# A change to a kernel

A Trainium2 kernel in Tile for eight cores. Each change is traced through the code before it is run; then its result is given, and at the end why.

## The reference

~~~python
import numpy as np
import jax
import jax.numpy as jnp
def _softmax(x, axis=-1):
    return jax.nn.softmax(x, axis=axis)
def _gelu(x):
    return jax.nn.gelu(x, approximate=True)
def _silu(x):
    return jax.nn.silu(x)
def _sigmoid(x):
    return jax.nn.sigmoid(x)
def _layernorm(x, axis=-1, eps=1e-05):
    m = jnp.mean(x, axis=axis, keepdims=True)
    v = jnp.var(x, axis=axis, keepdims=True)
    return (x - m) / jnp.sqrt(v + eps)
def _scatter_add(tgt, idx, src, axis=0):
    return tgt.at[idx].add(src)
def _segment_sum(src, seg, n):
    return jax.ops.segment_sum(src, seg, n)
kernel_name = 'mk_seq_preln_d1_jaxref_r8_90b794'
def setup_float32(seed: int=0):
    np.random.seed(seed)
    _w = jnp.asarray
    def _L0_attn_setup():
        import jax, jax.numpy as jnp
        import numpy as np
        N_HEAD = 16
        PAGE_SIZE = 32
        ROPE_THETA = 10000.0
        def _rope_tables(T, D, dtype):
            inv = 1.0 / ROPE_THETA ** (np.arange(0, D, 2, dtype=np.float32) / D)
            ang = np.outer(np.arange(T, dtype=np.float32), inv)
            return (jnp.asarray(np.cos(ang), dtype), jnp.asarray(np.sin(ang), dtype))
        def _apply_rope(x, cos, sin):
            x1 = x[..., 0::2]
            x2 = x[..., 1::2]
            c = cos[None, :, None, :]
            s = sin[None, :, None, :]
            out = jnp.stack([x1 * c - x2 * s, x1 * s + x2 * c], axis=-1)
            return out.reshape(x.shape)
        key = jax.random.key(0)
        ks = jax.random.split(key, 6)
        B, T, E = (2, 256, 128)
        L = E // 2
        sc = lambda fan: 1.0 / np.sqrt(fan)
        return {'x': jax.random.normal(ks[0], (B, T, E), jnp.float32), 'wq': jax.random.normal(ks[1], (E, E), jnp.float32) * sc(E), 'w_down': jax.random.normal(ks[2], (E, L), jnp.float32) * sc(E), 'wk_up': jax.random.normal(ks[3], (L, E), jnp.float32) * sc(L), 'wv_up': jax.random.normal(ks[4], (L, E), jnp.float32) * sc(L), 'wo': jax.random.normal(ks[5], (E, E), jnp.float32) * sc(E)}
    _L0_attn_in = _L0_attn_setup()
    def _L0_ffn_setup():
        import jax, jax.numpy as jnp
        import numpy as np
        E = 8
        K = 2
        D = 128
        F = 512
        FS = 256
        B, S = (2, 128)
        key = jax.random.key(0)
        ks = jax.random.split(key, 8)
        scale = jnp.float32(0.02)
        return {'x': jax.random.normal(ks[0], (B, S, D), jnp.float32), 'gate_w': jax.random.normal(ks[1], (E, D), jnp.float32) * scale, 'gate_k': jax.random.normal(ks[2], (E, D, F), jnp.float32) * scale, 'up_k': jax.random.normal(ks[3], (E, D, F), jnp.float32) * scale, 'down_k': jax.random.normal(ks[4], (E, F, D), jnp.float32) * scale, 'sh_gate': jax.random.normal(ks[5], (D, FS), jnp.float32) * scale, 'sh_up': jax.random.normal(ks[6], (D, FS), jnp.float32) * scale, 'sh_down': jax.random.normal(ks[7], (FS, D), jnp.float32) * scale}
    _L0_ffn_in = _L0_ffn_setup()
    _d = {'L0_attn_x': _L0_attn_in['x'], 'L0_attn_wq': _L0_attn_in['wq'], 'L0_attn_w_down': _L0_attn_in['w_down'], 'L0_attn_wk_up': _L0_attn_in['wk_up'], 'L0_attn_wv_up': _L0_attn_in['wv_up'], 'L0_attn_wo': _L0_attn_in['wo'], 'L0_ffn_gate_w': _L0_ffn_in['gate_w'], 'L0_ffn_gate_k': _L0_ffn_in['gate_k'], 'L0_ffn_up_k': _L0_ffn_in['up_k'], 'L0_ffn_down_k': _L0_ffn_in['down_k'], 'L0_ffn_sh_gate': _L0_ffn_in['sh_gate'], 'L0_ffn_sh_up': _L0_ffn_in['sh_up'], 'L0_ffn_sh_down': _L0_ffn_in['sh_down']}
    _x0 = _d['L0_attn_x']
    _d['L0_attn_x'] = jax.random.normal(jax.random.fold_in(jax.random.key(0), 1), (4, 1024, 128), dtype=_x0.dtype)
    del _x0
    return _d
def reference_float32(L0_attn_x, L0_attn_wq, L0_attn_w_down, L0_attn_wk_up, L0_attn_wv_up, L0_attn_wo, L0_ffn_gate_w, L0_ffn_gate_k, L0_ffn_up_k, L0_ffn_down_k, L0_ffn_sh_gate, L0_ffn_sh_up, L0_ffn_sh_down):
    def _L0_attn_ref(x, wq, w_down, wk_up, wv_up, wo):
        import jax, jax.numpy as jnp
        import numpy as np
        N_HEAD = 16
        PAGE_SIZE = 32
        ROPE_THETA = 10000.0
        def _rope_tables(T, D, dtype):
            inv = 1.0 / ROPE_THETA ** (np.arange(0, D, 2, dtype=np.float32) / D)
            ang = np.outer(np.arange(T, dtype=np.float32), inv)
            return (jnp.asarray(np.cos(ang), dtype), jnp.asarray(np.sin(ang), dtype))
        def _apply_rope(x, cos, sin):
            x1 = x[..., 0::2]
            x2 = x[..., 1::2]
            c = cos[None, :, None, :]
            s = sin[None, :, None, :]
            out = jnp.stack([x1 * c - x2 * s, x1 * s + x2 * c], axis=-1)
            return out.reshape(x.shape)
        B, T, E = x.shape
        H = N_HEAD
        D = E // H
        q = (x @ wq).reshape(B, T, H, D)
        lat = x @ w_down
        k = (lat @ wk_up).reshape(B, T, H, D)
        v = (lat @ wv_up).reshape(B, T, H, D)
        cos, sin = _rope_tables(T, D, x.dtype)
        q = _apply_rope(q, cos, sin)
        k = _apply_rope(k, cos, sin)
        scale = 1.0 / jnp.sqrt(jnp.asarray(D, x.dtype))
        scores = jnp.einsum('bqhd,bkhd->bhqk', q, k) * scale
        pages = jnp.arange(T) // PAGE_SIZE
        allowed = pages[None, :] <= pages[:, None]
        scores = jnp.where(allowed[None, None], scores, jnp.finfo(scores.dtype).min)
        attn = jax.nn.softmax(scores, axis=-1)
        out = jnp.einsum('bhqk,bkhd->bqhd', attn, v).reshape(B, T, E)
        return out @ wo
    def _L0_ffn_ref(x, gate_w, gate_k, up_k, down_k, sh_gate, sh_up, sh_down):
        import jax, jax.numpy as jnp
        import numpy as np
        E = 8
        K = 2
        D = 128
        F = 512
        FS = 256
        B, S = (2, 128)
        b, s, d = x.shape
        xt = x.reshape(-1, d)
        logits = xt @ gate_w.T
        scores = jax.nn.softmax(logits, axis=-1)
        topk_w, topk_i = jax.lax.top_k(scores, K)
        combine = (jax.nn.one_hot(topk_i, E, dtype=xt.dtype) * topk_w[..., None]).sum(axis=1)
        g = jnp.einsum('nd,edf->enf', xt, gate_k)
        u = jnp.einsum('nd,edf->enf', xt, up_k)
        a = jax.nn.silu(g) * u
        eo = jnp.einsum('enf,efd->end', a, down_k)
        y = jnp.einsum('end,ne->nd', eo, combine)
        shared = jax.nn.silu(xt @ sh_gate) * (xt @ sh_up) @ sh_down
        return (y + shared).reshape(b, s, d)
    x = L0_attn_x
    x = x + _L0_attn_ref(_layernorm(x, axis=-1), L0_attn_wq, L0_attn_w_down, L0_attn_wk_up, L0_attn_wv_up, L0_attn_wo)
    x = x + _L0_ffn_ref(_layernorm(x, axis=-1), L0_ffn_gate_w, L0_ffn_gate_k, L0_ffn_up_k, L0_ffn_down_k, L0_ffn_sh_gate, L0_ffn_sh_up, L0_ffn_sh_down)
    return x
_drawn_inputs = setup_float32
def setup_float32(seed=0):
    import zlib
    import numpy as np
    out = dict(_drawn_inputs(seed))
    spreads = {}
    factors = {'L0_ffn_gate_w': 8.0,
     'L0_ffn_gate_k': 8.0,
     'L0_ffn_up_k': 8.0,
     'L0_ffn_down_k': 8.0,
     'L0_ffn_sh_gate': 6.953,
     'L0_ffn_sh_up': 6.86,
     'L0_ffn_sh_down': 6.874}
    for name, (base, spread) in spreads.items():
        noise = np.random.default_rng([zlib.crc32(name.encode()), seed]).standard_normal(out[name].shape)
        drawn = base * np.exp(spread * noise) if base else spread * noise
        out[name] = jnp.asarray(drawn.astype(out[name].dtype))
    for name, factor in factors.items():
        out[name] = (out[name] * factor).astype(out[name].dtype)
    return out
def setup_inputs():
    return {k: jnp.asarray(v).astype(jnp.bfloat16) for k, v in setup_float32(0).items()}
def reference(**inputs):
    out = reference_float32(**{k: v.astype(jnp.float32) for k, v in inputs.items()})
    return jax.tree.map(lambda v: v.astype(jnp.bfloat16), out)
~~~

## The kernel

This version passes the check below.

~~~python
import numpy as np
import ml_dtypes
from contextlib import ExitStack
from concourse import mybir, bass
BF = mybir.dt.bfloat16
F32 = mybir.dt.float32
I32 = mybir.dt.int32
ACT = mybir.ActivationFunctionType
ALU = mybir.AluOpType
AX = mybir.AxisListType
B, T, E, H, D = 4, 1024, 128, 16, 8
NE, F, FS = 8, 512, 256
EPS = 1e-5
SCALE = float(1.0 / np.sqrt(D))
SAFE = 70.0
def _guard_tabs():
    e = np.arange(128)
    hb = (e[:, None] // 8 == e[None, :] // 8).astype(np.float32)
    q, key = np.arange(128)[:, None], np.arange(256)[None, :]
    nm = np.where(key // 32 <= q // 16, 0.0, -1e30)
    return np.concatenate([hb, nm, np.ones((128, 1))], axis=1).astype(np.float32)
def input_shard_spec():
    return {"L0_attn_x": (("core_a", "core_b"), None, None)}
def _rope():
    inv = 1.0 / 10000.0 ** (np.arange(0, D, 2, dtype=np.float32) / D)
    ang = np.outer(np.arange(T, dtype=np.float32), inv)
    e = np.arange(E)
    cos = np.cos(ang)[:, (e % D) // 2].T
    sin = np.sin(ang)[:, (e % D) // 2].T * np.where(e % 2 == 0, -1.0, 1.0)[:, None]
    return np.stack([cos, sin], axis=1).astype(ml_dtypes.bfloat16)
def _consts():
    c = np.zeros((128, 320), np.float32)
    c[:, 0:128] = np.eye(128)
    key, q = np.arange(128)[:, None], np.arange(64)[None, :]
    c[:, 128:192] = (key // 32) <= (q // 16)
    c[:, 192:256] = c[:, 128:192]
    for h in range(16):
        c[8 * h:8 * h + 8, 256 + h] = 1.0
    return c.astype(ml_dtypes.bfloat16)
def kernel(tc, ins, outs):
    nc = tc.nc
    x, out = ins["L0_attn_x"], outs[0]
    wq, wd = ins["L0_attn_wq"], ins["L0_attn_w_down"]
    wk, wv, wo = ins["L0_attn_wk_up"], ins["L0_attn_wv_up"], ins["L0_attn_wo"]
    gw, gk, uk, dk = ins["L0_ffn_gate_w"], ins["L0_ffn_gate_k"], ins["L0_ffn_up_k"], ins["L0_ffn_down_k"]
    sg, su, sd = ins["L0_ffn_sh_gate"], ins["L0_ffn_sh_up"], ins["L0_ffn_sh_down"]
    ropek_d = nc.inline_tensor(_rope(), name="ropek_tab")
    cst_d = nc.inline_tensor(_consts(), name="cst_tab")
    gt_d = nc.inline_tensor(_guard_tabs(), name="guard_tab")
    id32_d = nc.inline_tensor(np.eye(128, dtype=np.float32), name="id32_tab")
    with tc.sbuf_pool(name="w", bufs=1) as W, tc.sbuf_pool(name="wk", bufs=2) as K, \
            tc.psum_pool(name="ps", bufs=1) as PS, ExitStack() as stack:
        PA = stack.enter_context(tc.psum_pool(name="pa", bufs=1))
        def ps2(name, dtype=F32, shape=None):
            return PA.tile(shape or [128, 1024], dtype, tag="s", bufs=2, name=name)
        def psp(name, dtype=F32, shape=None):
            return PA.tile(shape or [128, 512], dtype, tag="p", bufs=1, name=name)
        def pst(name, dtype=F32, shape=None):
            return PS.tile(shape or [128, 512], dtype, tag="t", bufs=1, name=name)
        epst = W.tile([128, 1], F32, name="epst")
        nc.vector.memset(epst[:], EPS)
        zt = W.tile([128, 512], BF, name="zt")
        nc.vector.memset(zt[:], 0.0)
        wsq = W.tile([128, 1], F32, name="wsq")
        s2_pe = nc.tensor.snap((nc.tensor.partition_id() & 1) * 2)
        s2_dv = nc.vector.snap((nc.vector.partition_id() & 1) * 2)
        xt = W.tile([128, 2, 4, E], BF, name="xt")
        xr = x[0].rearrange("(hh p i) e -> hh p (i e)", i=4, hh=2)
        nc.sync.dma_start(out=xt[:, 0].rearrange("p i e -> p (i e)"), in_=xr[0])
        cst = W.tile([128, 320], BF, name="cst")
        nc.scalar.dma_start(out=cst[:], in_=cst_d[:])
        wd_s = W.tile([E, 64], BF, name="wd_s")
        nc.scalar.dma_start(out=wd_s[:], in_=wd[:])
        nc.sync.dma_start(out=xt[:, 1].rearrange("p i e -> p (i e)"), in_=xr[1])
        wkv_s = W.tile([64, 2, E], BF, name="wkv_s")
        nc.sync.dma_start(out=wkv_s[:, 0], in_=wk[:])
        nc.sync.dma_start(out=wkv_s[:, 1], in_=wv[:])
        nc.scalar.activation(wsq[:], epst[:], ACT.Sqrt, bias=epst[:])
        wq2 = W.tile([E, 2, E], BF, name="wq2")
        nc.sync.dma_start(out=wq2[:, 0], in_=wq[:])
        ropek = W.tile([128, 2, T], BF, name="ropek")
        nc.sync.dma_start(out=ropek[:, :, 0:512], in_=ropek_d[:, :, 0:512])
        nc.sync.dma_start(out=ropek[:, :, 512:], in_=ropek_d[:, :, 512:])
        ropeq = ropek[:].rearrange("e a (r i) -> e a r i", i=4)
        wo_s = W.tile([E, E], BF, name="wo_s")
        nc.sync.dma_start(out=wo_s[:], in_=wo[:])
        id32 = W.tile([128, 128], F32, name="id32")
        nc.sync.dma_start(out=id32[:], in_=id32_d[:])
        gtab = W.tile([128, 385], F32, name="gtab")
        nc.sync.dma_start(out=gtab[:], in_=gt_d[:])
        gw_s = W.tile([NE, E], BF, name="gw_s")
        nc.sync.dma_start(out=gw_s[:], in_=gw[:])
        sgu_s = W.tile([E, 2, FS], BF, name="sgu_s")
        nc.sync.dma_start(out=sgu_s[:, 0], in_=sg[:])
        nc.sync.dma_start(out=sgu_s[:, 1], in_=su[:])
        sd_s = W.tile([128, 2, E], BF, name="sd_s")
        nc.sync.dma_start(out=sd_s[:], in_=sd[:].rearrange("(p c) d -> p c d", c=2))
        gk_s = W.tile([E, NE, F], BF, name="gk_s")
        uk_s = W.tile([E, NE, F], BF, name="uk_s")
        dk_s = W.tile([128, NE, 4, E], BF, name="dk_s")
        for e0 in range(0, NE, 4):
            nc.sync.dma_start(out=gk_s[:, e0:e0 + 4], in_=gk[e0:e0 + 4].rearrange("n d f -> d n f"))
            nc.sync.dma_start(out=uk_s[:, e0:e0 + 4], in_=uk[e0:e0 + 4].rearrange("n d f -> d n f"))
            nc.sync.dma_start(out=dk_s[:, e0:e0 + 4], in_=dk[e0:e0 + 4].rearrange("n (p c) d -> p n c d", c=4))
        ident = cst[:, 0:128]
        dmask = cst[:, 128:256]
        hm = W.tile([128, H], F32, name="hm")
        nc.gpsimd.tensor_copy(out=hm[:], in_=cst[:, 256:272])
        va = W.tile([128, 8, H, 9], BF, name="va")
        nc.gpsimd.memset(va[:, :, :, 8:9], 1.0)
        warm = ps2("warm")
        nc.tensor.matmul(warm[:, 0:256], lhsT=zt[:, 0:128], rhs=zt[:, bass.ds(s2_pe, 256)], start=True, stop=True)
        for m in range(2):
            nc.tensor.matmul(warm[:, 512 * m:512 * m + 512], lhsT=zt[:, 0:128], rhs=zt[:], start=True, stop=True)
        wdv = W.tile([128, 1], BF, name="wdv")
        nc.vector.tensor_copy(out=wdv[:], in_=zt[:, bass.ds(s2_dv, 1)])
        def swap_pairs(eng, dst, src):
            d3 = dst.rearrange("k (n two) -> k n two", two=2)
            s3 = src.rearrange("k (n two) -> k n two", two=2)
            for a in range(2):
                if eng is nc.scalar:
                    eng.copy(out=d3[:, :, a], in_=s3[:, :, 1 - a])
                else:
                    eng.tensor_copy(out=d3[:, :, a], in_=s3[:, :, 1 - a])
        swap_pairs(nc.gpsimd, wq2[:, 1], wq2[:, 0])
        mv = W.tile([128, 2, 4, 2], F32, name="mv")
        rs = W.tile([128, 2, 4], F32, name="rs")
        xn = W.tile([128, 2, 4, E], BF, name="xn")
        xnT = W.tile([E, 256, 4], BF, name="xnT")
        xnf = xnT[:].rearrange("e p i -> e (p i)")
        wex = W.tile([128, 1], F32, name="wex")
        st = W.tile([128, 2, 4, 6], F32, name="st")
        def bn_stats(hh, i):
            nc.vector.bn_stats(out=st[:, hh, i], in_=xt[:, hh, i])
        def bn_aggr(hh):
            for i in range(4):
                nc.vector.bn_aggr(out=mv[:, hh, i], in_=st[:, hh, i])
        nb1 = W.tile([128, 2], F32, name="nb1")
        def ln1_norm(hh, i, eng):
            rsc = rs[:, hh, i:i + 1]
            if eng is nc.scalar:
                eng.activation(xn[:, hh, i], xt[:, hh, i], ACT.Identity, scale=rsc, bias=nb1[:, i:i + 1])
            else:
                eng.tensor_scalar(out=xn[:, hh, i], in0=xt[:, hh, i], scalar1=mv[:, hh, i, 0:1], scalar2=rsc,
                                  op0=ALU.subtract, op1=ALU.mult)
        def ln1_transpose(hh, g, ps):
            pt = ps("pt", BF, [128, 1024])
            ptv = pt[:, 0:256].rearrange("e (i p) -> e i p", i=2)
            for i in range(2):
                nc.tensor.transpose(ptv[:, i], xn[:, hh, 2 * g + i], ident)
            return ptv
        def ln1_evac(hh, g, ptv, eng):
            xh = xnf[:, 512 * hh:512 * hh + 512].rearrange("e (p i) -> e p i", i=4)[:, :, 2 * g:2 * g + 2]
            if eng is nc.scalar:
                eng.copy(out=xh, in_=ptv.rearrange("e i p -> e p i"))
            else:
                eng.tensor_copy(out=xh, in_=ptv.rearrange("e i p -> e p i"))
        qm = W.tile([128, 2, H, 256], BF, name="qm")
        qT = W.tile([128, 512], BF, name="qT")
        kT = W.tile([128, T], BF, name="kT")
        def proj_q_mm(hf, ps):
            q_ps = ps("q_ps")
            for a in range(2):
                nc.tensor.matmul(q_ps[:, 256 * a:256 * a + 256], lhsT=wq2[:, a],
                                 rhs=xnT[:, 128 * hf:128 * hf + 128, bass.ds(s2_pe, 2)], start=True, stop=True)
            return q_ps
        def proj_q_mult(hf, q_ps):
            tmp = K.tile([128, 2, 256], BF, name="rtmp")
            nc.vector.tensor_tensor(out=tmp[:].rearrange("e a (r j) -> e a r j", j=2),
                                    in0=q_ps[:, 0:512].rearrange("e (a r j) -> e a r j", a=2, j=2),
                                    in1=ropeq[:, :, 128 * hf:128 * hf + 128, bass.ds(s2_dv, 2)], op=ALU.mult)
            return tmp
        def proj_q_add(hf, tmp):
            nc.vector.tensor_tensor(out=qT[:, 256 * hf:256 * hf + 256], in0=tmp[:, 0], in1=tmp[:, 1], op=ALU.add)
        def proj_q(hf, ps):
            proj_q_add(hf, proj_q_mult(hf, proj_q_mm(hf, ps)))
        def mask_q(hf, h, eng):
            dst, src, sc = qm[:, hf, h], qT[:, 256 * hf:256 * hf + 256], hm[:, h:h + 1]
            if eng is nc.scalar:
                nc.scalar.activation(dst, src, ACT.Copy, scale=sc)
            else:
                eng.tensor_scalar_mul(dst, src, sc)
        def proj_k_mm(lo, n, ps):
            k_ps = ps("k_ps")
            for a in range(2):
                nc.tensor.matmul(k_ps[:, n * a:n * a + n], lhsT=wk2[:, a], rhs=xnf[:, lo:lo + n], start=True, stop=True)
            return k_ps
        def proj_k_mult(lo, n, k_ps):
            tmp = K.tile([128, 2, n], BF, name=f"rtmp{n}")
            nc.vector.tensor_tensor(out=tmp[:], in0=k_ps[:, 0:2 * n].rearrange("e (a n) -> e a n", a=2),
                                    in1=ropek[:, :, lo:lo + n], op=ALU.mult)
            return tmp
        def proj_k_add(lo, n, tmp):
            nc.vector.tensor_tensor(out=kT[:, lo:lo + n], in0=tmp[:, 0], in1=tmp[:, 1], op=ALU.add)
        def proj_k(lo, n, ps):
            proj_k_add(lo, n, proj_k_mult(lo, n, proj_k_mm(lo, n, ps)))
        def proj_v(c, ps):
            v_ps = ps("v_ps")
            for t in (2 * c, 2 * c + 1):
                nc.tensor.matmul(v_ps[:, 128 * (t % 2):128 * (t % 2) + 128], lhsT=xnf[:, 128 * t:128 * t + 128], rhs=wvc[:],
                                 start=True, stop=True)
            nc.vector.tensor_copy(out=va[:, 2 * c:2 * c + 2, :, 0:8],
                                  in_=v_ps[:, 0:256].rearrange("k (t h d) -> k t h d", t=2, d=8))
        last_pe = [None]
        def after_last(gen):
            with tc.issue_after(last_pe[0].ins):
                return next(gen, None)
        def emit_scores(hf, o_ps, pieces):
            s_ps = ps2("s_ps")
            off = 0
            locs = []
            for (pair, t) in pieces:
                q0 = max(0, 64 * t - 256 * hf)
                n = 256 - q0
                for b in range(2):
                    nc.tensor.matmul(s_ps[:, 512 * b + off:512 * b + off + n], lhsT=kT[:, 128 * t:128 * t + 128],
                                     rhs=qm[:, hf, 2 * pair + b, q0:256], start=True, stop=True)
                locs.append((pair, t, off, q0, n))
                off += n
            p_sb = K.tile([128, 2, 512], BF, name="p_sb", bufs=6)
            nc.scalar.activation(p_sb[:, :, 0:off], s_ps[:].rearrange("k (b n) -> k b n", b=2)[:, :, 0:off], ACT.Exp, scale=SCALE)
            def mask():
                dst = [(o, n) for (pair, t, o, q0, n) in locs if t >= 4 * hf]
                if dst:
                    if len(dst) == 4 and dst[1][0] != 128:
                        pd = p_sb[:].rearrange("k b (c n) -> k b c n", n=256)[:, :, :, 0:128]
                        md = dmask
                    else:
                        step = dst[1][0] - dst[0][0]
                        assert all(o == step * k for k, (o, n) in enumerate(dst))
                        pd = p_sb[:].rearrange("k b (c n) -> k b c n", n=step)[:, :, 0:len(dst), 0:64]
                        md = dmask[:, 0:64]
                    sh = [128, 2, pd.shape[2], pd.shape[3]]
                    nc.vector.tensor_tensor(out=pd, in0=pd, in1=md.unsqueeze(1).unsqueeze(1).to_broadcast(sh), op=ALU.mult)
            def av():
                todo = []
                for (pair, t, o, q0, n) in locs:
                    for b in range(2):
                        for m in range(2):
                            c0 = 128 * m - q0
                            if c0 <= -128:
                                continue
                            lo = max(c0, 0)
                            todo.append((lo - c0, m, 2 * pair + b, b, o + lo, t))
                todo.sort(key=lambda z: -z[0])
                for (p0, m, h, b, lo, t) in todo:
                    last_pe[0] = nc.tensor.matmul(o_ps[p0:128, 144 * m + 9 * h:144 * m + 9 * h + 9], lhsT=p_sb[:, b, lo:lo + 128 - p0],
                                     rhs=va[:, t, h], start=False, stop=False, skip_group_check=True)
            def finish():
                mask()
                av()
            finish.mask, finish.av = mask, av
            return finish
        gT = W.tile([E, NE], F32, name="gT")
        x2bs, xcs = {}, {}
        top2 = W.tile([128, 2, 8], F32, name="top2")
        nc.gpsimd.memset(top2[:], 3e38)
        mhalf = W.tile([128, 2], F32, name="mhalf")
        nc.gpsimd.memset(mhalf[:], -0.5)
        memo = {}
        def wt(shape, dtype, name):
            if name not in memo:
                memo[name] = W.tile(shape, dtype, name=name)
            return memo[name]
        def transition(hf, o_ps, mk_y, redo=False):
            cpy = (lambda o, i: nc.scalar.copy(out=o, in_=i)) if hf else (lambda o, i: nc.vector.tensor_copy(out=o, in_=i))
            an = wt([128, 2, H, D], BF, name=f"an{hf}")
            if not redo:
                ov = o_ps[:, 0:288].rearrange("p (m h n) -> p m h n", m=2, n=9)
                rden = wt([128, 2, H], F32, name=f"rden{hf}")
                for m in range(2):
                    nc.vector.reciprocal(rden[:, m], ov[:, m, :, 8])
                for m in range(2):
                    nc.vector.tensor_tensor(out=an[:, m], in0=ov[:, m, :, 0:8], in1=rden[:, m].unsqueeze(2).to_broadcast([128, H, D]), op=ALU.mult)
            yield
            aT_ps = pst("aT_ps", BF, [128, 1024])
            for m in range(2):
                nc.tensor.transpose(aT_ps[:, 128 * m:128 * m + 128], an[:, m].rearrange("p h d -> p (h d)"), ident)
            y_ps = mk_y()
            nc.tensor.matmul(y_ps[:, 0:256], lhsT=ident, rhs=xt[:, hf, bass.ds(s2_pe, 2)], start=True, stop=False, skip_group_check=True)
            aT = wt([E, 2, 128], BF, name=f"aT{hf}")
            yield
            cpy(aT[:], aT_ps[:, 0:256].rearrange("e (r j) -> e j r", j=2))
            yield
            for j in range(2):
                nc.tensor.matmul(y_ps[:, 128 * j:128 * j + 128], lhsT=aT[:, j], rhs=wo_s[:],
                                 start=False, stop=False, skip_group_check=True)
            yield
            st2 = wt([128, 2, 6], F32, name=f"st2{hf}")
            mv2 = wt([128, 2, 2], F32, name=f"mv2{hf}")
            for j in range(2):
                nc.vector.bn_stats(out=st2[:, j], in_=y_ps[:, 128 * j:128 * j + 128])
            for j in range(2):
                nc.vector.bn_aggr(out=mv2[:, j], in_=st2[:, j])
            r = wt([128, 2], F32, name=f"r{hf}")
            v = wt([128, 2], F32, name=f"v{hf}")
            nc.gpsimd.tensor_scalar_add(v[:], mv2[:, :, 1], EPS)
            if hf:
                nb2 = wt([128, 2], F32, name=f"nb2{hf}")
                nc.gpsimd.tensor_scalar_mul(nb2[:], mv2[:, :, 0], -1.0)
            nc.gpsimd.tensor_tensor(out=r[:], in0=v[:], in1=mhalf[:], op=ALU.pow)
            xn2 = wt([128, 2, E], F32, name=f"xn2{hf}")
            if hf:
                nc.gpsimd.tensor_tensor(out=nb2[:], in0=nb2[:], in1=r[:], op=ALU.mult)
            yield
            for j in range(2):
                if hf:
                    nc.scalar.activation(xn2[:, j], y_ps[:, 128 * j:128 * j + 128], ACT.Identity, scale=r[:, j:j + 1], bias=nb2[:, j:j + 1])
                else:
                    nc.vector.tensor_scalar(out=xn2[:, j], in0=y_ps[:, 128 * j:128 * j + 128], scalar1=mv2[:, j, 0:1], scalar2=r[:, j:j + 1],
                                            op0=ALU.subtract, op1=ALU.mult)
            yield
            x2_ps = pst("x2_ps")
            for j in range(2):
                nc.tensor.transpose(x2_ps[:, 128 * j:128 * j + 128], xn2[:, j], id32[:])
            x2f = wt([E, 256], F32, name=f"x2f{hf}")
            x2b = wt([E, 256], BF, name=f"x2b{hf}")
            yield
            cpy(x2f[:], x2_ps[:, 0:256])
            cpy(x2b[:], x2_ps[:, 0:256])
            yield
            lg_ps = pst("lg_ps")
            for j in range(2):
                nc.tensor.matmul(lg_ps[:, NE * j:NE * j + NE], lhsT=x2f[:, 128 * j:128 * j + 128], rhs=gT[:], start=True, stop=True)
            lg = lg_ps[:, 0:16].rearrange("p (j n) -> p j n", j=2)
            yield
            top = wt([128, 2, 8], F32, name=f"top{hf}")
            for j in range(2):
                nc.vector.max(out=top[:, j], in_=lg[:, j])
            z = wt([128, 2, NE], F32, name=f"z{hf}")
            th = wt([128, 2, NE], F32, name=f"th{hf}")
            ex = wt([128, 2, NE], F32, name=f"ex{hf}")
            nc.vector.tensor_tensor(out=z[:], in0=top[:, :, 0:1].to_broadcast([128, 2, NE]), in1=lg, op=ALU.subtract)
            pick = wt([128, 2, NE], F32, name=f"pick{hf}")
            nc.vector.tensor_copy(out=top2[:, :, 0:2], in_=top[:, :, 0:2])
            for j in range(2):
                nc.vector.match_replace(out=pick[:, j], in_to_replace=top2[:, j], in_values=lg[:, j], imm_value=3e38)
            yield
            nc.scalar.activation(th[:], z[:], ACT.Tanh, scale=0.5)
            num = wt([128, 2, NE], F32, name=f"num{hf}")
            nc.gpsimd.tensor_scalar_add(z[:], th[:], 1.0)
            nc.gpsimd.tensor_scalar(out=num[:], in0=th[:], scalar1=-1.0, scalar2=1.0, op0=ALU.mult, op1=ALU.add)
            nc.gpsimd.tensor_scalar(out=pick[:], in0=pick[:], scalar1=1e38, scalar2=None, op0=ALU.is_ge)
            yield
            nc.vector.reciprocal(z[:], z[:])
            nc.gpsimd.tensor_tensor(out=ex[:], in0=num[:], in1=z[:], op=ALU.mult)
            nc.gpsimd.tensor_tensor(out=pick[:], in0=pick[:], in1=ex[:], op=ALU.mult)
            yield
            den = wt([128, 2], F32, name=f"den{hf}")
            nc.vector.reduce_sum(out=den[:], in_=ex[:], axis=AX.X)
            nc.vector.reciprocal(den[:], den[:])
            cw = wt([128, 2, NE], BF, name=f"cw{hf}")
            nc.gpsimd.tensor_tensor(out=cw[:], in0=pick[:], in1=den[:].unsqueeze(2).to_broadcast([128, 2, NE]), op=ALU.mult)
            xc = wt([E, NE, 256], BF, name=f"xc{hf}")
            xnb = wt([128, 2, E], BF, name=f"xnb{hf}")
            (nc.vector if redo else nc.gpsimd).tensor_copy(out=xnb[:], in_=xn2[:])
            dg = wt([128, 2, NE, 128], BF, name=f"dg{hf}")
            def diag(g, j, eng=nc.gpsimd):
                eng.tensor_tensor(out=dg[:, j, 4 * g:4 * g + 4], in0=ident.unsqueeze(1).to_broadcast([128, 4, 128]),
                                  in1=cw[:, j, 4 * g:4 * g + 4].unsqueeze(2).to_broadcast([128, 4, 128]), op=ALU.mult)
            x2bs[hf], xcs[hf] = x2b, xc
            for g in range(2):
                for j in range(1 if hf else 2):
                    diag(g, j)
            if hf:
                yield
                diag(0, 1, nc.vector)
                yield
                diag(1, 1, nc.vector)
            for n in range(0, NE, 2):
                yield
                xc_ps = pst("xc_ps")
                for n1 in range(2):
                    for j in range(2):
                        nc.tensor.matmul(xc_ps[:, 256 * n1 + 128 * j:256 * n1 + 128 * j + 128], lhsT=xnb[:, j], rhs=dg[:, j, n + n1],
                                         start=True, stop=True)
                yield
                cpy(xc[:, n:n + 2].rearrange("e n t -> e (n t)"), xc_ps[:])
        class Pair:
            def __init__(self, y_ps, ws, x2, ux, split):
                self.y, self.ws, self.x2, self.ux, self.split = y_ps, ws, x2, ux, split
                self.sl = K.tile([128, 512], BF, name="sl", bufs=3)
                self.a = K.tile([128, 512], BF, name="a", bufs=4)
            def tile(self, name):
                return PF.tile([128, 512], F32, tag="f", bufs=5, name=name)
            def mm(self, ps, k, w, rhs):
                nc.tensor.matmul(ps[:, 256 * k:256 * k + 256], lhsT=w, rhs=rhs, start=True, stop=True)
            def first(self):
                self.p0 = self.tile("f0")
                (g0, u0, _), (g1, u1, _) = self.ws
                self.mm(self.p0, 0, g0, self.x2)
                self.mm(self.p0, 1, *((u0, self.ux) if self.split else (g1, self.x2)))
            def second(self):
                self.p1 = self.tile("f1")
                (g0, u0, _), (g1, u1, _) = self.ws
                self.mm(self.p1, 0, *((g1, self.x2) if self.split else (u0, self.ux)))
                self.mm(self.p1, 1, u1, self.ux)
            def silu(self):
                if self.split:
                    for k, ps in enumerate((self.p0, self.p1)):
                        nc.scalar.activation(self.sl[:, 256 * k:256 * k + 256], ps[:, 0:256], ACT.Silu)
                else:
                    nc.scalar.activation(self.sl[:], self.p0[:], ACT.Silu)
            def mult(self):
                if self.split:
                    for k, ps in enumerate((self.p0, self.p1)):
                        c = slice(256 * k, 256 * k + 256)
                        nc.vector.tensor_tensor(out=self.a[:, c], in0=ps[:, 256:512], in1=self.sl[:, c], op=ALU.mult)
                else:
                    nc.vector.tensor_tensor(out=self.a[:], in0=self.p1[:], in1=self.sl[:], op=ALU.mult)
            def down(self, k):
                for j in range(2):
                    nc.tensor.matmul(self.y[:, 128 * j:128 * j + 128], lhsT=self.a[:, 256 * k + 128 * j:256 * k + 128 * j + 128],
                                     rhs=self.ws[k][2], start=False, stop=False, skip_group_check=True)
        sgv = sgu_s[:].rearrange("d g (p c) -> d g c p", c=2)
        gkv = gk_s[:].rearrange("d n (p c) -> d n c p", c=4)
        ukv = uk_s[:].rearrange("d n (p c) -> d n c p", c=4)
        NB = 2 + 4 * NE
        LAG = 6
        def pair(hf, p):
            x2b, xc = x2bs[hf], xcs[hf]
            if p == 0:
                return Pair(ys[hf], [(sgv[:, 0, c], sgv[:, 1, c], sd_s[:, c]) for c in range(2)], x2b[:], x2b[:], False)
            n, c0 = divmod(2 * p - 2, 4)
            ws = [(gkv[:, n, c], ukv[:, n, c], dk_s[:, n, c]) for c in (c0, c0 + 1)]
            return Pair(ys[hf], ws, x2b[:], xc[:, n], hf == 1 and 2 * p + 2 == NB)
        def ffn(hook):
            ps = []
            for i in range(2 * NB + LAG):
                p, k = divmod(i, 2)
                if p < NB:
                    if k == 0:
                        ps.append(pair(p // (NB // 2), p % (NB // 2)))
                        ps[p].first()
                    else:
                        ps[p].second()
                if k == 0 and 0 <= p - 1 < NB:
                    ps[p - 1].silu()
                if k == 1 and 0 <= p - 1 < NB:
                    ps[p - 1].mult()
                if i >= LAG:
                    ps[(i - LAG) // 2].down(k)
                if i in (NB + LAG + 2, 2 * NB + LAG - 1):
                    send(i // NB - 1, ys[i // NB - 1])
                hook(i)
        ovw = out[:].rearrange("b (hf p s j) e -> hf p b (s j e)", hf=2, p=128, s=2)
        def send(hf, y_ps):
            mine = W.tile([128, 256], BF, name=f"mine{hf}")
            every = W.tile([128, 8, 256], BF, name=f"every{hf}")
            nc.vector.tensor_copy(out=mine[:], in_=y_ps[:, 0:256])
            with tc.collective(replica_groups=[list(range(8))], shared_outs=[every[:]], sems=1) as cc:
                (recv,) = cc.sems
                cc.remote_dma_broadcast_einops(every[:], mine[:], remote_sem=recv, repeat="R p f -> S p R f")
                cc.wait_inc(recv, 16, acquire=[every[:]])
            ev = every[:].rearrange("p (b s) f -> p b (s f)", s=2)
            for b in range(2):
                eng = nc.scalar if (hf == 1 and b == 1) else nc.sync
                eng.dma_start(out=ovw[hf][:, 2 * b:2 * b + 2], in_=ev[:, 2 * b:2 * b + 2])
        def masks(hf, lo, hi, eng=nc.vector):
            if eng is nc.gpsimd:
                sh = [128, hi - lo, 256]
                eng.tensor_tensor(out=qm[:, hf, lo:hi], in0=qT[:, 256 * hf:256 * hf + 256].unsqueeze(1).to_broadcast(sh),
                                  in1=cst[:, 256 + lo:256 + hi].unsqueeze(2).to_broadcast(sh), op=ALU.mult)
                return
            for h in range(lo, hi):
                mask_q(hf, h, eng)
        MANUAL = {mybir.EngineType.PE, mybir.EngineType.DVE, mybir.EngineType.Activation}
        oB = PS.tile([128, 512], F32, tag="o", bufs=1, name="oB")
        oA = PS.tile([128, 512], F32, tag="y", bufs=1, name="oA")
        def keep_warm(n):
            for _ in range(n):
                nc.tensor.matmul(oA[:, 0:128], lhsT=zt[:, 0:128], rhs=zt[:, 0:128], start=True, stop=True, skip_group_check=True)
        with tc.manual_schedule(engines=MANUAL):
            for i in range(4):
                bn_stats(0, i)
            bn_aggr(0)
            for i in range(3):
                bn_stats(1, i)
            wdT_ps = ps2("wdT_ps", BF, [128, 2048])
            nc.tensor.transpose(wdT_ps[0:64, 0:128], wd_s[:], ident)
            wdT = W.tile([64, E], BF, name="wdT")
            sd = W.tile([128, 2, 4], F32, name="sd")
            nc.scalar.activation(sd[:, 0], mv[:, 0, :, 1], ACT.Sqrt, bias=epst[:])
            nc.scalar.copy(out=wdT[:], in_=wdT_ps[0:64, 0:128])
            wc_ps = ps2("wc_ps")
            nc.tensor.matmul(wc_ps[:, 0:256], lhsT=wdT[:], rhs=wkv_s[:].rearrange("l a e -> l (a e)"), start=True, stop=True)
            nc.tensor.matmul(oB[:, 0:288], lhsT=zt[:, 0:128], rhs=zt[:, 0:288], start=True, stop=False, skip_group_check=True)
            nc.vector.reciprocal(rs[:, 0], sd[:, 0])
            wk2 = W.tile([E, 2, E], BF, name="wk2")
            wvc = W.tile([E, E], BF, name="wvc")
            nc.scalar.copy(out=wk2[:, 0], in_=wc_ps[:, 0:128])
            swap_pairs(nc.scalar, wk2[:, 1], wc_ps[:, 0:128])
            for i in range(3):
                ln1_norm(0, i, nc.vector)
            ln1_norm(0, 3, nc.gpsimd)
            pt0 = ln1_transpose(0, 0, psp)
            pt1 = ln1_transpose(0, 1, pst)
            keep_warm(5)
            ln1_evac(0, 0, pt0, nc.scalar)
            bn_stats(1, 3)
            ln1_evac(0, 1, pt1, nc.vector)
            bn_aggr(1)
            nc.scalar.copy(out=wvc[:], in_=wc_ps[:, 128:256])
            nc.scalar.activation(sd[:, 1], mv[:, 1, :, 1], ACT.Sqrt, bias=epst[:])
            nc.scalar.activation(wex[:], sd[:, 1, 0:1], ACT.Exp, scale=-1.0)
            q_ps = proj_q_mm(0, ps2)
            k_ps = proj_k_mm(0, 128, ps2)
            keep_warm(13)
            qt = proj_q_mult(0, q_ps)
            kt = proj_k_mult(0, 128, k_ps)
            proj_q_add(0, qt)
            proj_k_add(0, 128, kt)
            masks(0, 0, 2)
            nc.vector.reciprocal(rs[:, 1], sd[:, 1])
            masks(0, 2, 3)
            nc.vector.scalar_tensor_tensor(out=nb1[:], in0=mv[:, 1, 0:2, 0], scalar=-1.0, in1=rs[:, 1, 0:2], op0=ALU.mult, op1=ALU.mult)
            masks(0, 3, 4, nc.scalar)
            ln1_norm(1, 0, nc.scalar)
            ln1_norm(1, 1, nc.scalar)
            masks(0, 12, 14, nc.gpsimd)
            masks(0, 14, 16, nc.gpsimd)
            ln1_norm(1, 2, nc.gpsimd)
            ln1_norm(1, 3, nc.gpsimd)
        ys = {}
        def mk_y(hf, tag):
            def f():
                if hf not in ys:
                    ys[hf] = PS.tile([128, 512], F32, tag=tag, bufs=1, name=f"y{hf}")
                return ys[hf]
            return f
        mxq = W.tile([128, 1], F32, name="mxq")
        mxk = W.tile([128, 2], F32, name="mxk")
        gfl = W.tile([128, 2], F32, name="gfl")
        cnt = W.tile([1, 1], I32, name="cnt")
        def absmax(dst, src):
            nc.vector.tensor_reduce(out=dst, in_=src, axis=AX.X, op=ALU.max, apply_absolute_value=True)
        def guard_bound():
            absmax(mxk[:, 1:2], kT[:, 512:1024])
            nc.vector.tensor_tensor(out=mxk[:, 0:1], in0=mxk[:, 0:1], in1=mxk[:, 1:2], op=ALU.max)
            nc.vector.tensor_tensor(out=gfl[:, 0:1], in0=mxk[:, 0:1], in1=mxq[:], op=ALU.mult)
            yield
            b_ps = psp("b_ps")
            nc.tensor.matmul(b_ps[:, 0:1], lhsT=gtab[:, 0:128], rhs=gfl[:, 0:1], start=True, stop=True)
            nc.vector.tensor_scalar(out=gfl[:, 1:2], in0=b_ps[:, 0:1], scalar1=SCALE, scalar2=SAFE, op0=ALU.mult, op1=ALU.is_le)
            yield
            c_ps = psp("c_ps")
            nc.tensor.matmul(c_ps[0:1, 0:1], lhsT=gfl[:, 1:2], rhs=gtab[:, 384:385], start=True, stop=True)
            nc.vector.tensor_copy(out=cnt[:], in_=c_ps[0:1, 0:1])
        def safe_head(h):
            o_ps = psp("so_ps")
            sv = K.tile([128, 1024], F32, name="sv", bufs=1)
            sp = K.tile([128, 1024], BF, name="sp", bufs=1)
            pT = K.tile([128, 1024], BF, name="pT", bufs=1)
            mx = K.tile([128, 4], F32, name="smx", bufs=1)
            rd = K.tile([128, 4], F32, name="srd", bufs=1)
            for u in range(4):
                hf, m = u // 2, u % 2
                nk = 256 * (u + 1)
                s_ps = ps2("ss_ps")
                for c in range(0, nk, 512):
                    ce = min(c + 512, nk)
                    nc.tensor.matmul(s_ps[:, c:ce], lhsT=qm[:, hf, bass.ds(h, 1), 128 * m:128 * m + 128], rhs=kT[:, c:ce],
                                     start=True, stop=True)
                if u:
                    nc.vector.tensor_copy(out=sv[:, 0:nk - 256], in_=s_ps[:, 0:nk - 256])
                nc.vector.tensor_tensor(out=sv[:, nk - 256:nk], in0=s_ps[:, nk - 256:nk], in1=gtab[:, 128:384], op=ALU.add)
                nc.vector.reduce_max(out=mx[:, u:u + 1], in_=sv[:, 0:nk], axis=AX.X)
                nc.vector.tensor_scalar_mul(mx[:, u:u + 1], mx[:, u:u + 1], -SCALE)
                nc.scalar.activation(sp[:, 0:nk], sv[:, 0:nk], ACT.Exp, scale=SCALE, bias=mx[:, u:u + 1])
                pT_ps = ps2("pT_ps", BF, [128, 2048])
                for t in range(nk // 128):
                    nc.tensor.transpose(pT_ps[:, 128 * t:128 * t + 128], sp[:, 128 * t:128 * t + 128], ident)
                nc.vector.tensor_copy(out=pT[:, 0:nk], in_=pT_ps[:, 0:nk])
                for t in range(nk // 128):
                    nc.tensor.matmul(o_ps[:, 9 * u:9 * u + 9], lhsT=pT[:, 128 * t:128 * t + 128], rhs=va[:, t, bass.ds(h, 1)],
                                     start=(t == 0), stop=(t == nk // 128 - 1))
            ov = o_ps[:, 0:36].rearrange("p (u n) -> p u n", n=9)
            nc.vector.reciprocal(rd[:], ov[:, :, 8])
            for u in range(2):
                nc.vector.tensor_scalar_mul(memo["an0"][:, u, bass.ds(h, 1)], ov[:, u:u + 1, 0:8], rd[:, u:u + 1])
            oav = oA[:, 0:288].rearrange("p (m h n) -> p m h n", m=2, n=9)
            for m in range(2):
                nc.vector.tensor_copy(out=oav[:, m, bass.ds(h, 1)], in_=ov[:, 2 + m:3 + m])
        engs = mybir.ALL_ENGINES
        trB = transition(0, oB, mk_y(0, "o"))
        gb = guard_bound()
        tiles = [(0, oB, [(2 * g, 0), (2 * g + 1, 0)]) for g in range(4)]
        tiles += [(0, oB, [(4 * g + k, 2) for k in range(4)]) for g in range(2)]
        tiles += [(0, oB, [(2 * g, 3), (2 * g, 1), (2 * g + 1, 3), (2 * g + 1, 1)]) for g in range(4)]
        NT0 = len(tiles)
        tiles += [(1, oA, [(p, 0), (p, 1)]) for p in range(8)] + [(1, oA, [(p, 2), (p, 3)]) for p in range(6)]
        tiles += [(1, oA, [(2 * g, 4), (2 * g + 1, 4)]) for g in range(2)]
        tiles += [(1, oA, [(2 * g, 6), (2 * g + 1, 6), (4 + g, 4)]) for g in range(4)]
        tiles += [(1, oA, [(2 * g, 7), (2 * g, 5), (2 * g + 1, 7), (2 * g + 1, 5)]) for g in range(4)]
        tiles += [(1, oA, [(p, 2), (p, 3)]) for p in range(6, 8)]
        NT = len(tiles)
        fin = []
        stepsB = (2, 3, 3, 4, 5, 7, 9, 10, 11, 12, 13, 14, 15, 19, 20, 21, 22, 23, 24, 25, 26)
        def hook0(g):
            if g == 0:
                masks(0, 4, 8)
            if g == 1:
                masks(0, 8, 12)
                proj_k(128, 256, psp)
            if g == 2:
                proj_v(0, pst)
            if g == 3:
                proj_k(384, 128, psp)
            if g == 4:
                proj_v(1, psp)
                memo["pt0"] = ln1_transpose(1, 0, pst)
                ln1_evac(1, 0, memo["pt0"], nc.vector)
            if g == 5:
                memo["pt1"] = ln1_transpose(1, 1, psp)
                ln1_evac(1, 1, memo["pt1"], nc.vector)
            if g == 6:
                proj_q(1, psp)
                for p in (3, 5, 7):
                    masks(1, 2 * p, 2 * p + 2, nc.gpsimd)
            if g == 7:
                masks(1, 0, 2)
            if g == 8:
                masks(1, 2, 4)
            if g == 9:
                gT_ps = pst("gT_ps", BF, [128, 1024])
                nc.tensor.transpose(gT_ps[:, 0:NE], gw_s[:], ident[0:NE, 0:NE])
                nc.vector.tensor_copy(out=gT[:], in_=gT_ps[:, 0:NE])
                nc.tensor.matmul(oA[:, 0:288], lhsT=zt[:, 0:128], rhs=zt[:, 0:288], start=True, stop=False, skip_group_check=True)
        def hook1(i):
            if i in (0, 1, 2):
                masks(1, 4 * i + 4, 4 * i + 6)
            if i in (6, 12):
                proj_k(768 if i == 12 else 512, 256, psp)
            if i in (8, 14):
                proj_v(3 if i == 14 else 2, psp)
            if i == 8:
                absmax(mxk[:, 0:1], kT[:, 0:512])
            if i == 16:
                absmax(mxq[:], qT[:])
            if i in (17, 19, 21):
                next(gb, None)
            for _ in range(stepsB.count(i)):
                next(trB, None)
        with tc.manual_schedule(engines=MANUAL):
            for g in range(NT + 3):
                if g < NT:
                    fin.append(emit_scores(*tiles[g]))
                if 0 <= g - 2 < NT:
                    fin[g - 2].mask()
                if g == NT:
                    wps = psp("wps")
                if g >= NT:
                    nc.tensor.matmul(wps[:], lhsT=zt[:, 0:128], rhs=zt[:], start=True, stop=True)
                if 0 <= g - 3:
                    fin[g - 3].av()
                hook0(g) if g < NT0 else hook1(g - NT0)
            nok = nc.values_load(cnt[:], engines=engs, min_val=0, max_val=128)
        with tc.If(nok < 128, preferred_fallthrough_block=True):
            with tc.For_i(0, H, hint_engines=()) as h:
                safe_head(h)
            for _ in transition(0, None, mk_y(0, "o"), redo=True):
                pass
        stack.close()
        PF = stack.enter_context(tc.psum_pool(name="pf", bufs=1, reuse_waits="tile"))
        trA = transition(1, oA, mk_y(1, "y"))
        stepsA = (0, 2, 4, 6, 9, 15, 17, 18, 20, 23, 24, 26, 28, 30, 31, 32, 34, 38, 40, 46, 48, 54, 56)
        def hook(i):
            for _ in range(stepsA.count(i)):
                next(trA, None)
        with tc.manual_schedule(engines=MANUAL):
            ffn(hook)
~~~

## The check

Each version is built for the chip and then run in the instruction-level simulator with its race detector on. The run must end, and the outputs must be finite and agree with the reference within bounds. A version can fail by a data race, a semaphore race, a deadlock, NaN or inf, wrong values, a read of memory that it has not written, or a refusal by the build. The simulator fills memory that was never written with NaN and refuses most reads of bytes that still belong to an earlier tile. Tile gives a tile its slot at its first write; tiles of one tag take their slots in the order in which the code first writes them, while other ready work may be reordered; a deadlock over slots is found when the kernel is built. The race detector takes semaphore waits and drains, with what follows from them, as order. Queue order serves between TensorE's matmuls and transposes, except in the row-tile case below; on another engine it does not order a compute instruction's write after an earlier compute instruction's read, whatever the distance. It also counts as data races, when nothing orders them, two engines on one PSUM bank and 32-partition quadrant, reads included; two matmuls from different row tiles of one tiling mode into one bank and quadrant; and two Pool instructions in which different Q7 cores both read or both write the same 16 partitions, the cores being counted from each operand's start partition. A wait on an engine's compute instruction covers its earlier compute instructions. Most reads of SBUF or PSUM bytes last written under another tensor's name are refused, padding included.

## Change 1, to the kernel above

~~~diff
--- before.py
+++ after.py
@@ -201,10 +201,6 @@
                                  start=True, stop=True)
             nc.vector.tensor_copy(out=va[:, 2 * c:2 * c + 2, :, 0:8],
                                   in_=v_ps[:, 0:256].rearrange("k (t h d) -> k t h d", t=2, d=8))
-        last_pe = [None]
-        def after_last(gen):
-            with tc.issue_after(last_pe[0].ins):
-                return next(gen, None)
         def emit_scores(hf, o_ps, pieces):
             s_ps = ps2("s_ps")
             off = 0
@@ -217,7 +213,7 @@
                                      rhs=qm[:, hf, 2 * pair + b, q0:256], start=True, stop=True)
                 locs.append((pair, t, off, q0, n))
                 off += n
-            p_sb = K.tile([128, 2, 512], BF, name="p_sb", bufs=6)
+            p_sb = K.tile([128, 2, 512], BF, name="p_sb", bufs=8)
             nc.scalar.activation(p_sb[:, :, 0:off], s_ps[:].rearrange("k (b n) -> k b n", b=2)[:, :, 0:off], ACT.Exp, scale=SCALE)
             def mask():
                 dst = [(o, n) for (pair, t, o, q0, n) in locs if t >= 4 * hf]
@@ -243,14 +239,11 @@
                             lo = max(c0, 0)
                             todo.append((lo - c0, m, 2 * pair + b, b, o + lo, t))
                 todo.sort(key=lambda z: -z[0])
-                for (p0, m, h, b, lo, t) in todo:
-                    last_pe[0] = nc.tensor.matmul(o_ps[p0:128, 144 * m + 9 * h:144 * m + 9 * h + 9], lhsT=p_sb[:, b, lo:lo + 128 - p0],
-                                     rhs=va[:, t, h], start=False, stop=False, skip_group_check=True)
-            def finish():
-                mask()
-                av()
-            finish.mask, finish.av = mask, av
-            return finish
+                return [lambda a=a: one(*a) for a in todo]
+            def one(p0, m, h, b, lo, t):
+                nc.tensor.matmul(o_ps[p0:128, 144 * m + 9 * h:144 * m + 9 * h + 9], lhsT=p_sb[:, b, lo:lo + 128 - p0],
+                                 rhs=va[:, t, h], start=False, stop=False, skip_group_check=True)
+            return mask, av
         gT = W.tile([E, NE], F32, name="gT")
         x2bs, xcs = {}, {}
         top2 = W.tile([128, 2, 8], F32, name="top2")
@@ -585,8 +578,8 @@
         trB = transition(0, oB, mk_y(0, "o"))
         gb = guard_bound()
         tiles = [(0, oB, [(2 * g, 0), (2 * g + 1, 0)]) for g in range(4)]
+        tiles += [(0, oB, [(2 * g, 3), (2 * g, 1), (2 * g + 1, 3), (2 * g + 1, 1)]) for g in range(4)]
         tiles += [(0, oB, [(4 * g + k, 2) for k in range(4)]) for g in range(2)]
-        tiles += [(0, oB, [(2 * g, 3), (2 * g, 1), (2 * g + 1, 3), (2 * g + 1, 1)]) for g in range(4)]
         NT0 = len(tiles)
         tiles += [(1, oA, [(p, 0), (p, 1)]) for p in range(8)] + [(1, oA, [(p, 2), (p, 3)]) for p in range(6)]
         tiles += [(1, oA, [(2 * g, 4), (2 * g + 1, 4)]) for g in range(2)]
@@ -594,7 +587,7 @@
         tiles += [(1, oA, [(2 * g, 7), (2 * g, 5), (2 * g + 1, 7), (2 * g + 1, 5)]) for g in range(4)]
         tiles += [(1, oA, [(p, 2), (p, 3)]) for p in range(6, 8)]
         NT = len(tiles)
-        fin = []
+        fin, avq = [], []
         stepsB = (2, 3, 3, 4, 5, 7, 9, 10, 11, 12, 13, 14, 15, 19, 20, 21, 22, 23, 24, 25, 26)
         def hook0(g):
             if g == 0:
@@ -604,10 +597,10 @@
                 proj_k(128, 256, psp)
             if g == 2:
                 proj_v(0, pst)
+                proj_k(384, 128, psp)
             if g == 3:
-                proj_k(384, 128, psp)
+                proj_v(1, pst)
             if g == 4:
-                proj_v(1, psp)
                 memo["pt0"] = ln1_transpose(1, 0, pst)
                 ln1_evac(1, 0, memo["pt0"], nc.vector)
             if g == 5:
@@ -646,13 +639,17 @@
                 if g < NT:
                     fin.append(emit_scores(*tiles[g]))
                 if 0 <= g - 2 < NT:
-                    fin[g - 2].mask()
+                    fin[g - 2][0]()
                 if g == NT:
                     wps = psp("wps")
                 if g >= NT:
                     nc.tensor.matmul(wps[:], lhsT=zt[:, 0:128], rhs=zt[:], start=True, stop=True)
                 if 0 <= g - 3:
-                    fin[g - 3].av()
+                    avq += fin[g - 3][1]()
+                    n = len(avq) if g >= NT - 1 or g == NT0 + 2 else 10
+                    for f in avq[:n]:
+                        f()
+                    avq = avq[n:]
                 hook0(g) if g < NT0 else hook1(g - NT0)
             nok = nc.values_load(cnt[:], engines=engs, min_val=0, max_val=128)
         with tc.If(nok < 128, preferred_fallthrough_block=True):
~~~

### Trace

1. Hunks in order.
 - `last_pe` and `after_last` are deleted.
 - `p_sb` goes from 6 to 8 slots in pool `wk`.
 - `av` now returns a list of closures over a new `one`, and `emit_scores` returns the tuple `mask, av` instead of `finish`.
 - In the hf=0 tile list, the four (3,1,3,1) tiles move ahead of the two t=2 tiles.
 - `avq` is added.
 - In `hook0`, `proj_k(384, 128, psp)` moves from g=3 to g=2, and `proj_v(1, ...)` moves from g=4 on PSUM tag "p" to g=3 on tag "t".
 - In the main loop, `fin[g - 2][0]()` replaces `.mask()`, and AV matmuls go through `avq`, at most 10 per trip, all of them when `g >= NT - 1 or g == NT0 + 2`.

2. Deleted names. `after_last` has no call in the kernel, and `last_pe` was used only there and in the old `av`. `.mask` and `.av` were used only in the main loop, which is rewritten. No edge is lost, since `issue_after` was never entered.

3. Closures. The `todo` tuple is `(lo - c0, m, 2 * pair + b, b, o + lo, t)` and `one` takes `(p0, m, h, b, lo, t)`: same order. `a=a` binds each tuple at creation. `one` captures `p_sb` and `o_ps` of its own `emit_scores` call, and it is defined before `av` is called. The new kernel-level `n` and `f` shadow nothing: `emit_scores`, `mask`, `av`, `transition` and `pair` each bind their own `n`, and `mk_y` defines its own `f`.

4. AV matmuls per tile.
 - Two t=0 pieces for hf=0: q0=0 and both m count, so 2×2×2 = 8.
 - Four t=2 pieces: q0=128, m=0 gives c0=-128 and is skipped, so 4×2 = 8.
 - (3,1,3,1): t=3 gives 2 and t=1 gives 4, so 12.
 - hf=1: 8 for each tile, and 12 for each of the four (7,5,7,5) tiles.
 - NT0 = 4+4+2 = 10, and NT = 10+8+6+2+4+4+2 = 36.

5. Does any oB matmul come after oB is read? Tiles 0..3 have 8 each, tiles 4..7 have 12, tiles 8 and 9 have 8. Queue by trip:
 - g=3..6: 8 in, 8 out, 0 left.
 - g=7: 12 in, 10 out, 2 left.
 - g=8: 4 left; g=9: 6 left; g=10: 8 left.
 - g=11: 8+8 = 16, 6 left.
 - g=12: 6+8 = 14, and `g == NT0 + 2` empties it.
 Tile 9 is the last hf=0 tile and enters at g=12 through `fin[9]`. `hook1(2)`, which first advances `trB` and reads `o_ps[:, 0:288]`, comes after the drain in the same trip. `y0` takes slot "o" only at the second `trB` step, at i=3. The suspicion of a late accumulate closes on that flush.

6. The end of the run. Tiles 10..29 enter at g=13..32 with 8 each and leave at once. g=33 has 12 and leaves 2; g=34 has 14 and leaves 4; g=35 is NT-1, so 4+12 = 16 all go. g=36..38 drain tiles 33..35 whole. The last trip is g=38 (`range(39)`), so the queue ends empty before `values_load`, `safe_head` and `transition(1, oA, ...)`.

7. Is oA ready for its first accumulate? The zeroing `matmul(oA[:, 0:288], ..., start=True)` is in `hook0(9)`. Tile 10's matmuls run at g=13, later in the manually kept PE order. The Trainium skill's PSUM page says a `first_mm` matmul clears bits over the whole bank and sets them on its own columns, and matmuls complete in program order. Thus every `start=False` matmul on columns 0..287 adds, in whichever tile order. The same holds for oB. Only the summation order shifts, which is rounding.

8. Row tiles. Each AV matmul has K=128 (`p_sb[:, ...]` and `va[:, t, h]`), so only the column position changes (p0=0 or 64). Mixing leftovers of one tile with the next keeps a single row position, so no row-tile collision on the bank arises.

9. Are kT columns written before the reordered scores? Tile 4 is now emitted at g=4 and reads t=3 (kT 384..511) and t=1 (128..255). `proj_k(128, 256)` is in `hook0(1)` and covers 128..383; `proj_k(384, 128)` is in `hook0(2)` and covers 384..511. Both precede g=4. Their input `xnf[:, 0:512]` comes from the prelude's two `ln1_evac(0, ...)`. Tiles 8 and 9 read t=2, written since g=1.

10. Are va rows written before AV? Tile 0's AV at g=3 reads `va[:, 0]`, from `proj_v(0)` at g=2. Tile 4's AV enters at g=7 and reads t=3 and t=1; `proj_v(1)` at g=3 writes t=2,3. The ones column is memset early. Closed.

11. Are qm heads ready? Tiles 4..7 use pairs 0..7 in the order of tiles 0..3: heads 0-3 from the prelude, 4-7 from `hook0(0)`, 8-11 from `hook0(1)`, 12-15 from gpsimd. Tile 3 already reads 12-15, so tile 7 needs nothing new.

12. PSUM slots under the fixed engine orders. Tag "t": `proj_v(0)` at g=2, `proj_v(1)` at g=3, `pt0` at g=4, each emptied by a DVE copy emitted before the next writer. Tag "p": `proj_k(128, 256)` g=1, `proj_k(384, 128)` g=2, `pt1` g=5, each with its DVE reader before the next. Within g=2 the PE's second projection waits for the DVE mult of g=1, which waits only on PE work of g=1. DVE's `mask` of tile 0 at g=2 waits for exp(0), which depends on scores(0). No cycle. Widths: `v_ps` uses 256 of 512 columns and `k_ps` for n=128 uses 256.

13. `p_sb` slots. exp(g) takes the slot of tile g-8. Tile g-8 enters the queue at trip g-5; the largest remainder is 8, under one trip's 10, so its last matmul is issued by trip g-4. Scores(g) come after that on PE, so ACT waits only for earlier PE work. Example: tile 12 needs tile 4, which enters at g=7 and is finished at g=8. Closed.

14. Diagonal masks. `mask` still runs at g-2, before its tile enters `avq` at g-3. For (3,1,3,1) the offsets are 0, 64, 256, 320; `dst[1][0]` is 64, so the 256-stride branch takes columns 0..127 of each half, which are the two diagonal 64-blocks. Columns read by AV stay below off=512, all written by exp.

15. SBUF. The growth is 2×2048 = 4096 bytes per partition. W is near 100 KiB (qm 16 KiB, FFN weights 24 KiB, two transitions about 26 KiB, collectives 9 KiB), and `wk` near 38 KiB. About 140 of the roughly 208 KiB the SBUF page gives, so far from the limit.

16. Weighing. No fault was found. The riskiest new access is the delayed oB accumulation against the read in `trB`; it closes on `g == NT0 + 2`, where `n = len(avq)`. The next is tile 4's read of kT 384..511, closed by `proj_k(384, 128, psp)` in `hook0(2)`. The forecast is a pass.

Verdict before the run: it passes the check (chance of passing: 94 in 100).

### Result

The version passed the check.

## Why change 1 passed

A near version gave wrong values:

~~~text
AssertionError: relative error 4.014985e-02 > 2e-2
assert 0.040149846734547565 < 0.02
~~~

From that version to this one:

~~~diff
--- before.py
+++ after.py
@@ -647,5 +647,5 @@
                 if 0 <= g - 3:
                     avq += fin[g - 3][1]()
-                    n = len(avq) if g >= NT - 1 else 10
+                    n = len(avq) if g >= NT - 1 or g == NT0 + 2 else 10
                     for f in avq[:n]:
                         f()
~~~

The riskiest place is the last accumulation into `oB`. `avq` issues at most 10 AV matmuls a trip, and the hf=0 tiles with 12 leave a backlog: 8 after g=10, 6 after g=11. At g=12 tile 9 adds 8, making 14. In the same trip `hook1(2)` makes the first step of `trB`, which reads `o_ps[:, 0:288]` to normalise. The clause `g == NT0 + 2` (10 + 2 = 12) issues all 14 before that read.

The near version lacks only that clause. It issues 10 at g=12 and leaves 4. Recounted, they are tile 9's last: heads 12 to 15, key block 2, query half `m=1`. They are issued at g=13, after the reads of `o_ps` in the code, so `an` lacks their numerator and denominator parts. The values stay finite, which fits `relative error 4.014985e-02 > 2e-2`; the message names no tensor, so the link rests on the one differing line.

At g=13 they still precede `hook1(3)`, where `y0` takes slot "o". Dependencies between accesses to a tile follow the order in which the code writes them, so a read placed before an accumulate is kept before it, and the result is merely incomplete.

On a chip. No chip run of this version is shown, and a pass in the simulator leaves that open.

The trace in hindsight. Step 5 decided it: its backlog of 2, 4, 6, 8, 6 and then 14 recounts correctly, and it closed on `g == NT0 + 2`, the very clause whose absence the near version shows to cost accuracy. Step 6's end-of-run count also holds: 2 left at g=33, 4 at g=34, then 16 issued at g=35. Step 15 is a rounded estimate, and the build's acceptance settles in practice that 8 slots of `p_sb` fit. The pass also agrees with step 12, which found no slot cycle.

To carry over. When accumulating matmuls are moved into a queue with a per-trip limit, count the backlog at the trip where the accumulator is first read, and find the line that empties the queue before that read.
